# A change to a kernel

A Trainium2 kernel in raw Bass. Each change is traced through the code before it is run; then its result is given, and at the end why.

## The inputs

From the reference program:

~~~python
kernel_name = 'mk_seq_preln_d1_jaxref_r4_c3c013'
~~~

The reference program's inputs, by name, type and shape:

~~~text
L0_attn_x: float32 [4, 2048, 512]
L0_attn_time_maa_k: float32 [1, 1, 512]
L0_attn_time_maa_v: float32 [1, 1, 512]
L0_attn_time_maa_r: float32 [1, 1, 512]
L0_attn_time_maa_g: float32 [1, 1, 512]
L0_attn_time_decay: float32 [32, 1]
L0_attn_time_faaaa: float32 [32, 1]
L0_attn_Wr: float32 [512, 512]
L0_attn_Wk: float32 [512, 512]
L0_attn_Wv: float32 [512, 512]
L0_attn_Wg: float32 [512, 512]
L0_attn_Wo: float32 [512, 512]
L0_attn_gamma: float32 [512]
L0_attn_beta: float32 [512]
L0_ffn_W0: float32 [2048, 512]
L0_ffn_bias0: float32 [2048]
L0_ffn_W1: float32 [512, 2048]
L0_ffn_bias1: float32 [512]
~~~

## The kernel

This version passes the check below. Parts that the changes do not touch are left out, as marked.

~~~python
from contextlib import ExitStack
import numpy as np
import concourse.bass as bass
from concourse import mybir
F32, F16, I32, U16 = mybir.dt.float32, mybir.dt.float16, mybir.dt.int32, mybir.dt.uint16
ALU = mybir.AluOpType
ACT = mybir.ActivationFunctionType
AX = mybir.AxisListType
P = 128
C = 512
H, N = 32, 16
G = C // P
HID = 2048
Q = 64
BT, NT = 256, 2
NCH = BT // Q
# ... lines 17 to 19 left out
RING = 5
# ... lines 21 to 31 left out
def rsqrt_step(eng, k, done, at, x, y, t):
# ... lines 33 to 36 left out
    elif k == 1:
        op = eng.tensor_scalar(y.bitcast(I32), t.bitcast(I32), -1.0, float(RSQRT_MAGIC), ALU.mult, ALU.add)
# ... lines 39 to 42 left out
    else:
        op = eng.scalar_tensor_tensor(out=y, in0=t, scalar=1.5, in1=y, op0=ALU.add, op1=ALU.mult)
    op.then_inc(done, 1)
PASSES = ((0, 0), (0, 1), (1, 0))
STACK_PER = 16 * 3
STEADY = 3
BY_DMA = STEADY + 1
K_, R_, V_, G_, O_ = range(5)
ORDER = (K_, R_, V_, G_, O_)
PIECES = 8
PREPARED_AT = (("X", "V1", "sc0", "G0", "sc1", "G1", "sc2", "sc3"), ("V1", "sc0", "G0", "sc1", "G1", "sc2", "Wo0", "sc3"))
DIAGONALS = 3
SQRT_BIAS = 0x1FC00000
POW2_PER = 7
def piece(n, place):
# ... lines 58 to 63 stand in the diff
    def sb(name, shape, dt=F32, own=ctx):
        return own.enter_context(nc.sbuf_tensor(name, shape, dt))
    def ps(name, shape, dt=F32):
        return ctx.enter_context(nc.psum_tensor(name, shape, dt))
    def sem(name):
        return ctx.enter_context(nc.semaphore(name))
    maas = [a[f"L0_attn_time_maa_{m}"] for m in "krvg"]
    weights = [a[f"L0_attn_W{m}"] for m in "krvgo"]
    decay, bonus, gamma, beta = (a[f"L0_attn_{v}"] for v in ("time_decay", "time_faaaa", "gamma", "beta"))
    W0, W1 = a["L0_ffn_W0"], a["L0_ffn_W1"]
    def x_rows(x, n):
        return x[NT * n:NT * n + NT, :, :].rearrange("t p c -> p t c")
    ident = sb("ident", [P, P])
    WT = sb("WT", [P, 5, 2, G, C], F16)
    rho = sb("rho", [P, 5])
    f_rho = sb("f_rho", [P, PIECES + 1])
    f_scl = sb("f_scl", [P, PIECES + 1])
    f_sum = sb("f_sum", [P, 2 * PIECES])
    f_most = sb("f_most", [P, 1])
    ring = sb("ring", [P, RING, 2, 2 * C], F16)
    hT = sb("hT", [P, NH, BT], F16)
# ... lines 85 to 91 stand in the diff
    wsf = sb("wsf", [P, G])
    flag = sb("flag", [P, nb + 1])
    gam = sb("gam", [P, G])
    bet = sb("bet", [P, G])
    gn_eps = sb("gn_eps", [P, 1])
    half_rho_g = sb("half_rho_g", [P, 1])
    out_scale = sb("out_scale", [P, 1])
    b0 = sb("b0", [P, NH])
    b1 = sb("b1", [P, C])
    xa = sb("xa", [P, NT, C])
    bn = sb("bn", [P, NT, 6])
    mv = sb("mv", [P, 2, NT, 2])
    rs_a, rs_r, rs_t = (sb(f"rs_{c}", [P, 2 * (NT + NT * H)]) for c in "art")
    rs_n = sb("rs_n", [P, 2, NT])
    xnT = sb("xnT", [P, G, BT + 1])
    dx = sb("dx", [P, G, BT])
    mixf = sb("mixf", [P, 2, G, BT])
# ... lines 109 to 114 stand in the diff
    s_ident, s_const, s_maa, s_tin, s_b = (sem(f"s_{v}") for v in ("ident", "const", "maa", "tin", "b"))
    s_xa, s_st, s_kx, s_rx = (sem(f"s_{v}") for v in ("xa", "st", "kx", "rx"))
    s_raw = [sem(f"s_raw{t}") for t in range(PIECES)]
    s_phT = [sem(f"s_phT{t}") for t in range(PIECES)]
    s_stash = [sem(f"s_stash{t}") for t in range(PIECES)]
    s_psq, s_pm, s_pall, s_pscl, s_ptr, s_phi, s_plo, s_diag, s_minus = (
        sem(f"s_{v}") for v in ("psq", "pm", "pall", "pscl", "ptr", "phi", "plo", "diag", "minus"))
    s_ones = sem("s_ones")
    s_xr = [sem(f"s_xr{t}") for t in range(2)]
    s_vbd = [sem(f"s_vbd{t}") for t in range(NT)]
    s_w = [sem(f"s_w{t}") for t in range(RING)]
    s_e0, s_n, s_x, s_t = (sem(f"s_{v}") for v in ("e0", "n", "x", "t"))
# ... lines 127 to 132 left out
    s_vh, s_vl, s_vw, s_vwh, s_vwl, s_kN, s_tg, s_gT = (
        sem(f"s_{v}") for v in ("vh", "vl", "vw", "vwh", "vwl", "kN", "tg", "gT"))
    s_sc, s_am, s_ah, s_al, s_av, s_in, s_kv, s_km, s_S, s_wsf, s_Sh, s_Sl, s_yi, s_y = (
        sem(f"s_{v}") for v in ("sc", "am", "ah", "al", "av", "in", "kv", "km", "S", "wsf", "Sh", "Sl", "yi", "y"))
# ... lines 137 to 141 left out
    ROWS, HEADS, LATER = range(3)
    EDGES = (0, NT, NT + NT * H, 2 * NT + NT * H)
# ... lines 144 to 150 left out
    def has(n):
        first = ROWS if n + 1 < nb else HEADS if n <= nb else LATER
        last = LATER if n >= 2 else HEADS if n >= 1 else ROWS
        return first, last
    def of_rows(first, last):
        return slice(int(first > ROWS), 1 + int(last == LATER))
    def dve_row_var(eng, n):
        first, last = has(n)
        if first == ROWS:
            eng.wait_ge(s_bn, 2 * NT * (n + 2))
        if last == LATER:
            eng.wait_ge(s_fbn, 2 * NT * (n - 1))
        at = of_rows(first, last)
        eng.tensor_scalar(rs_a[:, :].rearrange("p (k c) -> p k c", k=2)[:, at, 0:NT], mv[:, at, :, 1], LN_EPS, None,
                          ALU.add).then_inc(s_va, 1)
    def powers(n):
        return RSQRT_STEPS * (n + 1 + int(n > nb))
    def dve_power_half(eng, n, k):
        first, last = has(n)
        if k == 0:
            eng.wait_ge(s_va, n + 2)
            if first <= HEADS <= last:
                eng.wait_ge(s_gn, n)
        at = slice(EDGES[first], EDGES[last + 1])
        rsqrt_step(eng, k, s_rs, powers(n), rs_a[:, at], rs_r[:, at], rs_t[:, at])
    def dve_last_powers(eng, kind):
# ... lines 177 to 180 left out
        at = slice(EDGES[kind], EDGES[kind + 1])
# ... lines 182 to 184 left out
        at = of_rows(*has(n))
        eng.wait_ge(s_rs, powers(n) + RSQRT_STEPS)
        eng.scalar_tensor_tensor(out=rs_n[:, at, :], in0=mv[:, at, :, 0], scalar=-1.0,
                                 in1=rs_r[:, :].rearrange("p (k c) -> p k c", k=2)[:, at, 0:NT],
                                 op0=ALU.mult, op1=ALU.mult).then_inc(s_mean, 1)
# ... lines 190 to 193 left out
    def dve_mix(eng, n, m, g):
# ... lines 195 to 200 left out
        last = eng.scalar_tensor_tensor(out=mixf[:, m % 2, g, :], in0=dx[:, g, :], scalar=maa[:, m, g:g + 1],
                                        in1=xnT[:, g, 1:BT + 1], op0=ALU.mult, op1=ALU.add)
        if g == G - 1:
            last.then_inc(s_mix, 1)
# ... lines 205 to 209 left out
    def act_xT(eng, n):
# ... lines 211 to 214 left out
        for t in range(NT):
            eng.wait_ge(s_X, NT * n + t + 1)
            src = T32 if t else B[:, :]
            eng.activation(xnT[:, :, 1 + P * t:1 + P * t + P], src.rearrange("p (g t) -> p g t", g=G),
                           ACT.Copy).then_inc(s_xT, 1)
    def halves(fp32):
        return fp32.bitcast(U16).rearrange("p a (b h) -> p a b h", h=2)
    def act_x_words(eng, n):
        eng.wait_ge(s_xn, NT * (n + 1))
        eng.wait_ge(s_al, 8 * (n - 1))
        for h in range(2):
            eng.activation(x_words[:, h * NT * C:(h + 1) * NT * C].rearrange("p (t c) -> p t c", t=NT),
                           halves(xa[:, :, :])[:, :, :, h], ACT.Copy).then_inc(s_xw, 1)
    def sp_x_words(eng, n):
        eng.wait_ge(s_xw, 2 * (n - BY_DMA + 1))
        eng.wait_ge(s_av, NCH * (n - 1))
        eng.dma_start_transpose(x_wordsT.rearrange("p (k t) -> p k t", t=P), x_words).then_inc(s_xwT, 16)
    def act_x_join(eng, n):
# ... lines 233 to 236 left out
        src = x_wordsT.rearrange("p (h t g k) -> p h g t k", h=2, t=NT, g=G)
        dst = halves(xnT[:, :, 1:BT + 1]).rearrange("p g (t k) h -> p h g t k", t=NT)
        for h in range(2):
            eng.activation(dst[:, h], src[:, h], ACT.Copy).then_inc(s_xT, 1)
# ... lines 241 to 251 left out
    def pe_X(eng, n, t):
        eng.wait_ge(s_xn, NT * n + t + 1)
        dst = T32 if t else B
        for g in range(G):
            tr = eng.transpose(dst[:, rows(g)], xa[:, t, rows(g)], ident[:, :])
        tr.then_inc(s_X, 1)
    def place_of(j):
# ... lines 259 to 262 left out
        return x1[:, 1, :, :].rearrange("p t c -> p (t c)").bitcast(F16)
# ... lines 264 to 267 left out
    def sp_raw(eng, n, j):
        if n == 0:
            source = W0[2 * P * j:2 * P * (j + 1), :]
        else:
            eng.wait_ge(s_stash[j], 32)
            source = W1[:, 2 * P * j:2 * P * (j + 1)]
        if n == 0:
            eng.dma_start(raw_piece(j).rearrange("p (b c) -> p b c", b=2),
                          source.rearrange("(b p) c -> p b c", p=P)).then_inc(s_raw[j], 16)
        else:
            for i in range(2):
                eng.dma_start(raw_piece(j)[:, C * i:C * i + C].rearrange("p (b c) -> p b c", b=G),
                              source[:, P * i:P * i + P].rearrange("(b p) c -> p b c", p=P)).then_inc(s_raw[j], 16)
# ... lines 281 to 285 left out
        eng.activation(squares, raw_piece(j), ACT.Square, accum_out=f_sum[:, q:q + 1]).then_inc(s_psq, 1)
    def dve_power(eng, k, done, at, most, root, scale):
# ... lines 288 to 293 left out
        elif k == 2:
            op = eng.tensor_scalar(root.bitcast(I32), root.bitcast(I32), 1.0, float(SQRT_BIAS), ALU.mult, ALU.add)
# ... lines 296 to 306 left out
    def dve_weight_lo(eng, u, half, src):
        at = 2 * ORDER.index(u) + half
        eng.wait_ge(s_wlo, at)
        two = slice(2 * half, 2 * half + 2)
        eng.scalar_tensor_tensor(out=WT[:, u, 1, two, :], in0=src, scalar=scl[:, u:u + 1],
                                 in1=WT[:, u, 0, two, :], op0=ALU.mult, op1=ALU.subtract).then_inc(s_wlo, 1)
    def dve_factors(eng):
        eng.wait_ge(s_t, 9)
        eng.tensor_tensor(gn_eps[:, :], rho[:, K_:K_ + 1], rho[:, R_:R_ + 1], ALU.mult).then_inc(s_t, 1)
# ... lines 316 to 321 left out
        eng.wait_ge(s_t, 13)
        eng.tensor_scalar(gn_eps[:, :], gn_eps[:, :], GN_EPS * ATT_S ** 2, None, ALU.mult).then_inc(s_t, 1)
        eng.tensor_scalar(half_rho_g[:, :], rho[:, G_:G_ + 1], 0.5 / KS, None, ALU.mult).then_inc(s_t, 1)
        eng.tensor_tensor(out_scale[:, :], rho[:, G_:G_ + 1], rho[:, O_:O_ + 1], ALU.mult).then_inc(s_t, 1)
        eng.wait_ge(s_t, 16)
        eng.tensor_scalar(out_scale[:, :], out_scale[:, :], 1.0 / (KS * YG_S), None, ALU.mult).then_inc(s_t, 1)
        eng.wait_ge(s_t, 17)
    def prepare():
        own = ctx.enter_context(ExitStack())
        raw = sb("raw", [P, 5, G, C], F32, own)
        centring = sb("centring", [P, P], F32, own)
# ... lines 333 to 342 stand in the diff
        en = sb("en", [P, H], F32, own)
        en_mine = sb("en_mine", [P, G, 8], F32, own)
        ec = sb("ec", [P, G], F32, own)
        diag = sb("diag", [P, NT * 8, Q], F32, own)
        tp = (F[:, :, :], own.enter_context(nc.psum_tensor("tp1", [P, 2, C], F32))[:, :, :], Y)
        landed = [own.enter_context(nc.semaphore(f"landed{u}")) for u in range(5)]
        s_tab, s_means, s_sum, s_all, s_tr, s_hi = (
            own.enter_context(nc.semaphore(f"s_{v}")) for v in ("tab", "means", "sum", "all", "tr", "hi"))
        s_scl = [own.enter_context(nc.semaphore(f"s_scl{u}")) for u in ORDER]
# ... lines 352 to 363 stand in the diff
            eng.wait_ge(landed[u], full(u))
            if due(ORDER.index(u)):
                eng.wait_ge(s_sum, ORDER.index(u))
            eng.activation(junk[:, :], raw[:, u, :, :].rearrange("p b c -> p (b c)"), ACT.Square,
                           accum_out=sums[:, u:u + 1]).then_inc(s_sum, 1)
        def pe_mean(eng, u):
            eng.wait_ge(s_means, 1)
            eng.wait_ge(s_sum, ORDER.index(u) + 1)
            if u == R_:
                eng.wait_ge(s_xT, 1)
            if u != K_:
                eng.wait_ge(s_scl[ORDER[ORDER.index(u) - 1]], 1)
            eng.matmul(B[:, u:u + 1], means[:, :], sums[:, u:u + 1], start=True, stop=True).then_inc(s_all, 1)
        def dve_scale(eng, u):
            at = slice(u, u + 1)
# ... lines 379 to 395 left out
        def act_fades(eng):
            eng.wait_ge(s_n, 6)
            eng.activation(wb[:, :], wb[:, :], ACT.Exp).then_inc(s_x, 1)
            eng.activation(wk[:, :], wk[:, :], ACT.Exp).then_inc(s_x, 1)
            eng.activation(ws[:, :], ec[:, :], ACT.Exp, scale=-float(Q)).then_inc(s_x, 1)
        def dve_ep(eng):
            eng.wait_ge(s_e0, 1)
            for p in range(2):
                half = slice(Q * p, Q * p + Q)
                eng.tensor_scalar(ep[half, :], en[half, p:H:2], -1.0, None, ALU.mult).then_inc(s_ep, 1)
        def dve_exponents(eng):
            eng.wait_ge(s_tab, 48)
            eng.tensor_scalar(wb[:, :], en[:, :], ages[:, 0:1], None, ALU.mult).then_inc(s_n, 1)
            eng.tensor_scalar(wk[:, :], en[:, :], ages[:, 1:2], None, ALU.mult).then_inc(s_n, 1)
# ... lines 410 to 417 stand in the diff
                              up[:, :].unsqueeze(2).to_broadcast([P, nq, Q]), ALU.mult).then_inc(s_n, 1)
        def dve_tables(eng, half):
            mine = slice(nq // 2 * half, nq // 2 * (half + 1))
            eng.wait_ge(s_x, nq // 2 * (half + 1))
            eng.tensor_tensor(wmask[:, mine, :], wmask[:, mine, :],
                              after.unsqueeze(1).to_broadcast([P, nq // 2, Q]), ALU.mult).then_inc(s_t, 1)
        def dve_tables_rest(eng):
            dve_tables(eng, 1)
            eng.wait_ge(s_x, nq + 3)
            eng.tensor_scalar(wb[:, :], wb[:, :], ATT_S / STATE_S, None, ALU.mult).then_inc(s_t, 1)
            eng.tensor_scalar(wk[:, :], wk[:, :], STATE_S / KS, None, ALU.mult).then_inc(s_t, 1)
            eng.wait_ge(s_t, 2)
            eng.wait_ge(s_n, 7)
            eng.tensor_tensor(wmask[:, :, :], wmask[:, :, :], diag[:, :, :], ALU.add).then_inc(s_t, 1)
# ... lines 432 to 437 left out
        with nc.Block() as block:
            @block.sync
            def _(eng):
                eng.dma_start(xa[:, :, :], x_rows(x, 0)).then_inc(s_xa, 16)
                eng.dma_start(ident[:, :], consts["ident"]).then_inc(s_ident, 16)
                load(eng, K_)
# ... lines 444 to 446 left out
                load(eng, R_)
# ... lines 448 to 458 left out
            def _(eng):
                eng.wait_ge(s_ident, 16)
                def transposes(u, half):
                    if half == 0:
                        eng.wait_ge(landed[u], full(u))
# ... lines 464 to 468 left out
                    for i in range(2):
                        for b in range(G):
                            dst = tp[at % 3][:, i, rows(b)]
                            src = raw[:, u, b, rows(2 * half + i)]
                            if u == V_:
                                tr = eng.matmul(dst, src, centring[:, :], start=True, stop=True)
                            else:
                                tr = eng.transpose(dst, src, ident[:, :])
                    tr.then_inc(s_tr, 1)
                transposes(K_, 0)
                pe_mean(eng, K_)
                eng.wait_ge(s_scl[K_], 1)
                for t in range(NT):
                    pe_X(eng, 0, t)
                transposes(K_, 1)
                transposes(R_, 0)
                pe_mean(eng, R_)
                transposes(R_, 1)
# ... lines 487 to 496 left out
            def _(eng):
                eng.dma_start(en[:, :], decay.rearrange("h o -> (h o)").partition_broadcast(P)).then_inc(s_tab, 16)
                eng.dma_start(tabs[:, :], consts["tabs"]).then_inc(s_tab, 16)
# ... lines 500 to 504 left out
                eng.dma_start(headmask[:, :], consts["headmask"]).then_inc(s_tin, 16)
                eng.wait_ge(s_tab, 48)
                eng.activation(en[:, :], en[:, :], ACT.Exp).then_inc(s_e0, 1)
                act_exps(eng, 0)
                act_square(eng, K_)
                act_norm(eng, 0)
                act_xT(eng, 0)
                for half in range(2):
                    act_hi(eng, K_, half)
                act_square(eng, R_)
                act_mix_hi(eng, 0, 0)
                act_square(eng, V_)
                for half in range(2):
                    act_hi(eng, R_, half)
# ... lines 519 to 533 left out
            def _(eng):
# ... lines 535 to 545 left out
                dve_scale(eng, K_)
# ... lines 547 to 551 left out
                for half in range(2):
                    dve_lo(eng, K_, half)
                dve_scale(eng, R_)
# ... lines 555 to 558 left out
                for half in range(2):
                    dve_lo(eng, R_, half)
# ... lines 561 to 566 left out
                dve_tables_rest(eng)
        own.close()
    prepare()
    kT = sb("kT", [P, 2, G, BT], F16)
    rT = sb("rT", [P, 2, G, BT], F16)
    kx = sb("kx", [P, 4, G, BT], F16)
    rx = sb("rx", [P, 4, G, BT], F16)
    vbd = sb("vbd", [P, NT, 2, 2, 2, C // 2], F16)
    kN = sb("kN", [P, 2, G, NT, P], F16)
    vN = sb("vN", [P, NT, 2, 2, C // 2], F16)
    vw32 = sb("vw32", [P, C])
    vw = sb("vw", [P, NT, 2, C], F16)
# ... lines 579 to 587 stand in the diff
    gn_s = sb("gn_s", [P, NT, H])
    ygT = sb("ygT", [P, G, BT])
    yg = sb("yg", [P, 2, G, BT], F16)
    f_bn = sb("f_bn", [P, NT, 6])
    xh = sb("xh", [P, NT, C], F16)
    xT = sb("xT", [P, NT, G, P], F16)
    e16 = sb("e16", [P, NT, C], F16)
    minus_one = sb("minus_one", [P, P], F16)
    sc = ps("sc", [P, 2, C])
    x_words = att32[:, :, :].rearrange("p a c -> p (a c)").bitcast(U16)
    x_wordsT = att[:, 0, :, :].rearrange("p a c -> p (a c)").bitcast(U16)
    y_words = ygT[:, :, :].rearrange("p g t -> p (g t)").bitcast(U16)
# ... lines 600 to 605 left out
        return n < nb, 1 <= n <= nb, 2 <= n <= nb + 1, n + 1 < nb, 3 <= n <= nb + 2
    xT_words = xT[:, :, :, :].rearrange("p t g c -> p (t g c)").bitcast(F32)
    mean_of = xT_words[:, 0:P]
    diagonals = [xT_words[:, P * k + P:P * k + 2 * P] for k in range(DIAGONALS)]
    piece_mean = Y[:, 1, 0:PIECES]
    halves_of = [v[:, :, :].rearrange("p t c -> p (t c)") for v in (xh, e16)] + [vw32[:, :].bitcast(F16)]
    def high(q):
        return halves_of[q % PIECES % 3]
    def pe_piece_mean(eng, k):
        eng.wait_ge(s_ones, 1)
        if k == 0:
            eng.wait_ge(s_psq, PIECES)
# ... lines 618 to 624 stand in the diff
    def dve_piece_most(eng):
        eng.wait_ge(s_psq, 2 * PIECES)
        eng.tensor_reduce(f_most[:, :], f_sum[:, PIECES:2 * PIECES], AX.X, ALU.max).then_inc(s_pm, 1)
    def dve_piece_scale(eng, k):
        eng.wait_ge(s_pall, k + 1)
        at = slice(PIECES, PIECES + 1) if k else slice(0, PIECES)
        most = piece_mean[:, 0:1] if k else piece_mean
        for i in range(POW2_PER):
            dve_power(eng, i, s_pscl, POW2_PER * k, most, f_rho[:, at], f_scl[:, at])
    def act_minus_one(eng):
        eng.activation(minus_one[:, :], ident[:, :], ACT.Copy, scale=-1.0).then_inc(s_minus, 1)
# ... lines 636 to 651 left out
    def pe_prepare(eng, n, place):
# ... lines 653 to 664 left out
        for i in range(2):
            for b in range(G):
                at = C * i + P * b
                eng.matmul(F[:, i, rows(b)], raw_piece(q % PIECES)[:, at:at + P], diagonals[k % DIAGONALS],
                           start=(b == 0), stop=False)
            for b in range(G):
                at = C * i + P * b
                mm = eng.matmul(F[:, i, rows(b)], high(q)[:, at:at + P], minus_one[:, :],
                                start=False, stop=(b == G - 1))
        mm.then_inc(s_ptr, 1)
# ... lines 675 to 697 left out
    def pe_project_T(eng, out, w, n, m, half):
        for gg in range(2):
            g = 2 * half + gg
            for i, (a, b) in enumerate(PASSES):
                for kk in range(G):
                    mm = eng.matmul(out[:, gg * BT:(gg + 1) * BT], WT[:, w, a, kk, rows(g)],
                                    mix[:, m % 2, b, kk, :], start=(i == 0 and kk == 0), stop=(i == 2 and kk == G - 1))
        return mm
# ... lines 706 to 708 left out
    def pe_K(eng, n, half):
        if due(n):
            eng.wait_ge(s_am, 8 * (n - 1) + 7 + half)
        pe_project_T(eng, sc[:, half, :], K_, n, 0, half).then_inc(s_pK, 1)
    def pe_R(eng, n, half):
        if half == 0:
            if due(n - 1):
                eng.wait_ge(s_x1, NT * (n - 1))
            pe_project_T(eng, B, R_, n, 1, 0).then_inc(s_pR, 1)
        else:
            if due(NT * n):
                eng.wait_ge(s_y, NT * n)
# ... lines 721 to 727 stand in the diff
            eng.wait_ge(s_pscl, POW2_PER * n + 1)
        for i, (a, b) in enumerate(PASSES):
            for kk in range(G):
                mm = eng.matmul(Y[:, t, :], mix[:, 0, a, kk, rows(t)], WT[:, V_, b, kk, :],
                                start=(i == 0 and kk == 0), stop=(i == 2 and kk == G - 1))
        mm.then_inc(s_pV, 1)
    def pe_yT(eng, n):
        p = n - 1
        if n < nb:
            eng.wait_ge(s_kl, 2 * n + 2)
        else:
            eng.wait_ge(s_am, 8 * nb)
        for t in range(NT):
            eng.wait_ge(s_yn, NT * p + t + 1)
            for g in range(G):
                tr = eng.transpose(sc[:, t, rows(g)], y[:, t, rows(g)], ident[:, :])
            tr.then_inc(s_yT, 1)
    def pe_scores(eng, n, c):
        if c == 0:
            eng.wait_ge(s_kx, STACK_PER * (n + 1))
# ... lines 748 to 765 stand in the diff
        else:
            eng.wait_ge(s_vl, NT * n + 1)
        eng.wait_ge(s_km, NCH * n + 2 * t + 1)
        eng.wait_ge(s_vbd[t], 64 * (n + 1))
        eng.wait_ge(s_al, 8 * n + 4 * t + 4)
        for q in range(16):
# ... lines 772 to 778 stand in the diff
                    else:
                        mm = eng.matmul(pair[:, 0:2 * N], att[:, cc, 1, Q * q:Q * q + Q],
                                        vbd[:, t, cc, 0, :, N * q:N * q + N], start=False, stop=True)
                    if q == 15 and a == 1:
                        mm.then_inc(s_av, 1)
    def pe_from_state(eng, n, t):
        eng.wait_ge(s_km, NCH * n + 2 * t + 2)
        if n == 0 and t == 0:
            eng.wait_ge(s_zero, 2)
        if due(NCH * n + 2 * t + 1):
# ... lines 789 to 800 stand in the diff
                eng.wait_ge(s_xT, NT * (n + 2))
            else:
                eng.wait_ge(s_rl, 2 * n + 2)
            eng.wait_ge(s_vl, NT * n + 2)
        else:
            eng.wait_ge(s_km, NCH * n + 1)
            eng.wait_ge(s_y, NT * n + 1)
        eng.wait_ge(s_vwl, NT * n + t + 1)
        eng.wait_ge(s_vwh, NT * n + t + 1)
        eng.wait_ge(s_kN, 16 * (n + 1))
        for g in range(G):
# ... lines 812 to 820 stand in the diff
        if half == 0:
            pe_mixed(eng, n, 3)
            eng.wait_ge(s_rl, 2 * n + 1)
            if ahead:
                eng.wait_ge(s_xT, NT * (n + 1) + 1)
        else:
            eng.wait_ge(s_gT, 2 * n + 1)
        pe_project_T(eng, B, G_, n, 3, half).then_inc(s_pG, 1)
    def pe_Wo(eng, n, t):
        p = n - 1
        if t == 0:
# ... lines 832 to 838 left out
        for i, (a, b) in enumerate(PASSES):
            for kk in range(G):
                mm = eng.matmul(B[:, :], yg[:, a, kk, rows(t)], WT[:, O_, b, kk, :],
                                start=(i == 0 and kk == 0), stop=(i == 2 and kk == G - 1))
        mm.then_inc(s_Wo, 1)
    def up_place(f, j):
        return Y[:, j % 2, :] if f >= nb - 2 else F[:, j % 2, :]
    def pe_up(eng, n, j):
        f = n - 2
        use = UNITS * f + j
# ... lines 849 to 853 left out
        elif f == nb - 2:
            eng.wait_ge(s_y, NT * nb)
# ... lines 856 to 861 left out
        for i in range(2):
            for a in range(2):
                for kk in range(G):
                    mm = eng.matmul(up_place(f, j)[:, i * BT:(i + 1) * BT],
                                    ring[:, use % RING, i, a * C + kk * P:a * C + (kk + 1) * P], xT[:, :, kk, :],
                                    start=(kk == 0 and a == 0), stop=(kk == G - 1 and a == 1))
        mm.then_inc(s_up, 1)
# ... lines 869 to 871 left out
    def pe_last_down(eng):
        f = nb - 1
        eng.wait_ge(s_h, NH * nb)
        for t, at, width, count in LAST_PARTS:
            for j in range(4, 8):
# ... lines 877 to 879 left out
                for i in range(2):
                    k = 2 * j + i
                    for a in range(2):
                        mm = eng.matmul(last_place(t, at, width), hT[:, k, rows(t)],
                                        ring[:, use % RING, i, a * C + at:a * C + at + width],
                                        start=False, stop=(k == NH - 1 and a == 1))
            mm.then_inc(s_dn, count)
    def pe_down_of_last(eng, j):
        f = nb - 1
        use = UNITS * f + 8 + j
        eng.wait_ge(s_w[use % RING], 16 * (use // RING + 1))
        eng.wait_ge(s_h, NH * f + 2 * j + 2)
        for i in range(2):
            k = 2 * j + i
            for t, at, width, _ in LAST_PARTS:
# ... lines 895 to 898 left out
                for a in range(2):
                    mm = eng.matmul(last_place(t, at, width), hT[:, k, rows(t)],
                                    ring[:, use % RING, i, a * C + at:a * C + at + width],
                                    start=(k == 0 and a == 0), stop=False)
        mm.then_inc(s_dn, 1)
    def pe_down(eng, f, j):
# ... lines 905 to 907 left out
        use = UNITS * f + 8 + j
# ... lines 909 to 911 left out
        for i in range(2):
            k = 2 * j + i
            for t in range(NT):
# ... lines 915 to 918 left out
                for a in range(2):
                    mm = eng.matmul(F[:, t, :], hT[:, k, rows(t)], ring[:, use % RING, i, a * C:(a + 1) * C],
                                    start=(k == 0 and a == 0), stop=(k == NH - 1 and a == 1))
        mm.then_inc(s_dn, 1)
# ... lines 923 to 1044 left out
    def dve_lo(eng, projected, dst, half):
        g2 = slice(2 * half, 2 * half + 2)
        return eng.scalar_tensor_tensor(out=dst[:, 1, g2, :], in0=projected.rearrange("p (g t) -> p g t", g=2),
                                        scalar=1.0 / KS, in1=dst[:, 0, g2, :], op0=ALU.mult, op1=ALU.subtract)
# ... lines 1049 to 1051 left out
    def dve_R_lo(eng, n, half):
        eng.wait_ge(s_rh, 2 * n + half + 1)
        dve_lo(eng, T32 if half else B[:, :], rT, half).then_inc(s_rl, 1)
    def dve_variance(eng, n, t):
        eng.wait_ge(s_sq, NT * n + t + 1)
        eng.tensor_reduce(gn_s[:, t, :], by_head(ysq[:, :]), AX.X, ALU.add).then_inc(s_gs, 1)
    def dve_head_var(eng, n):
        eng.wait_ge(s_gs, NT * n + NT)
        eng.tensor_scalar(rs_a[:, NT:NT + NT * H], gn_s[:, :, :].rearrange("p t h -> p (t h)"), 1.0 / N, gn_eps[:, 0:1],
                          ALU.mult, ALU.add).then_inc(s_gn, 1)
    def dve_normalized(eng, n, t):
        if t == 0:
            eng.wait_ge(s_rs, powers(n + 2))
        at = NT + H * t
        eng.tensor_tensor(by_head(y[:, t, :]), by_head(y[:, t, :]),
                          rs_r[:, at:at + H].unsqueeze(2).to_broadcast([P, H, N]), ALU.mult).then_inc(s_yn, 1)
    def dve_gated(eng, n):
        eng.wait_ge(s_af, G * (n + 1))
        for half in range(2):
            g2 = slice(2 * half, 2 * half + 2)
            eng.tensor_tensor(ygT[:, g2, :], ygT[:, g2, :], gT[:, gate_at(n, half), :, :], ALU.mult).then_inc(s_yg, 1)
    def dve_residual(eng, n, t):
        eng.wait_ge(s_xr[n % 2], 16 * (n // 2 + 1))
        eng.wait_ge(s_Wo, NT * n + t + 1)
        eng.scalar_tensor_tensor(out=x1[:, n % 2, t, :], in0=B[:, :], scalar=out_scale[:, 0:1],
                                 in1=x1[:, n % 2, t, :], op0=ALU.mult, op1=ALU.add).then_inc(s_x1, 1)
# ... lines 1078 to 1080 left out
    def dve_vw(eng, n, t):
# ... lines 1082 to 1086 left out
        eng.tensor_tensor(by_head(vw32[:, :]), by_head(Y[:, t, :]), wk[:, :].unsqueeze(2).to_broadcast([P, H, N]),
                          ALU.mult).then_inc(s_vw, 1)
    def dve_V_lo(eng, n, t):
        eng.wait_ge(s_vh, NT * n + t + 1)
        for p in range(2):
            last = eng.scalar_tensor_tensor(
                out=vN[:, t, 1, p, :].rearrange("p (q d) -> p q d", d=N),
                in0=Y[:, t, :].rearrange("p (q a d) -> p a q d", a=2, d=N)[:, p], scalar=1.0 / KS,
                in1=vN[:, t, 0, p, :].rearrange("p (q d) -> p q d", d=N), op0=ALU.mult, op1=ALU.subtract)
        last.then_inc(s_vl, 1)
    def dve_weigh(eng, n, c):
        for x in range(2):
            eng.wait_ge(s_sc, 8 * n + 2 * c + x + 1)
            if due(8 * n + 2 * c - 1 + x):
                eng.wait_ge(s_al, 8 * n + 2 * c - 1 + x)
            eng.tensor_tensor(att32[:, x, :], sc[:, x, :], wmask[:, 8 * x:8 * x + 8, :].rearrange("p q i -> p (q i)"),
                              ALU.mult).then_inc(s_am, 1)
    def dve_weights_lo(eng, n, c):
        for x in range(2):
            eng.wait_ge(s_ah, 8 * n + 2 * c + x + 1)
            eng.tensor_tensor(att[:, c % 2, 1, C * x:C * x + C], att32[:, x, :], att[:, c % 2, 0, C * x:C * x + C],
                              ALU.subtract).then_inc(s_al, 1)
    def dve_state(eng, n, c):
        eng.wait_ge(s_kv, NCH * n + c + 1)
# ... lines 1111 to 1118 stand in the diff
            eng.scalar_tensor_tensor(out=dst, in0=src, scalar=flag[:, n + 1:n + 2], in1=mask,
                                     op0=ALU.mult, op1=ALU.mult).then_inc(s_km, 1)
        eng.wait_ge(s_km, NCH * n + c + 1)
        fading = ws
        if c == NCH - 1:
            eng.wait_ge(s_wsf, n + 1)
            fading = wsf
        if due(NCH * n + c):
            eng.wait_ge(s_Sl, NCH * n + c)
# ... lines 1128 to 1135 stand in the diff
        at = gate_at(n, half)
        eng.scalar_tensor_tensor(out=gT[:, at, :, :], in0=gT[:, at, :, :], scalar=1.0,
                                 in1=B[:, :].rearrange("p (g t) -> p g t", g=2),
                                 op0=ALU.add, op1=ALU.mult).then_inc(s_gT, 1)
    def dve_take_y(eng, n, t):
        eng.wait_ge(s_in, NCH * n + 2 * t + 2)
# ... lines 1142 to 1153 stand in the diff
        eng.wait_ge(s_ylo, NT * n + t + 1)
        eng.tensor_tensor(dst, halves[:, :, :, 0, :], sums, ALU.add).then_inc(s_y, 1)
    def dve_f_stats(eng, f):
        eng.wait_ge(s_x1, NT * (f + 1))
        for t in range(NT):
            eng.bn_stats(f_bn[:, t, :], x1[:, f % 2, t, :]).then_inc(s_fbn, 1)
        for t in range(NT):
            eng.wait_ge(s_fbn, 2 * NT * f + t + 1)
            eng.bn_aggr(mv[:, 1, t, :], f_bn[:, t, :]).then_inc(s_fbn, 1)
    def dve_e(eng, f):
        eng.wait_ge(s_dn, 8 * (f + 1))
        for t in range(NT):
            if due(NT * (f - 1) + t + 1):
                eng.wait_ge(s_o, NT * (f - 1) + t + 1)
            eng.scalar_tensor_tensor(out=e16[:, t, :], in0=F[:, t, :], scalar=f_rho[:, PIECES:PIECES + 1], in1=b1[:, :],
                                     op0=ALU.mult, op1=ALU.add).then_inc(s_e, 1)
    def dve_last_e(eng):
        f = nb - 1
        left = 4
        for i, (t, at, width, count) in enumerate(LAST_PARTS):
# ... lines 1174 to 1176 left out
            part = slice(at, at + width)
            eng.scalar_tensor_tensor(out=e16[:, t, part], in0=last_place(t, at, width),
                                     scalar=f_rho[:, PIECES:PIECES + 1],
                                     in1=b1[:, part], op0=ALU.mult, op1=ALU.add).then_inc(s_e, 1)
            eng.wait_ge(s_e, NT * f + i + 1)
            eng.tensor_tensor(x1[:, f % 2, t, part], e16[:, t, part], x1[:, f % 2, t, part], ALU.add).then_inc(s_o, 1)
# ... lines 1183 to 1207 left out
        for half in range(2):
# ... lines 1209 to 1264 left out
    def dve_step(eng, n):
# ... lines 1266 to 1280 left out
        if n <= nb + 1:
# ... lines 1282 to 1285 left out
            if n == 0:
                dve_weight_lo(eng, O_, 0, Y)
# ... lines 1288 to 1394 left out
    def act_project_hi(eng, projected, at, dst, half, src, made):
        eng.wait_ge(projected, at)
        eng.activation(dst[:, 0, 2 * half:2 * half + 2, :], src.rearrange("p (g t) -> p g t", g=2), ACT.Copy,
# ... lines 1398 to 1403 left out
    def act_R_hi(eng, n, half):
        if due(n) and half == 0:
            eng.wait_ge(s_rx, STACK_PER * n)
            eng.wait_ge(s_in, NCH * n)
        act_project_hi(eng, s_pR, 2 * n + half + 1, rT, half, T32 if half else B[:, :], s_rh)
    def act_V_hi(eng, n, t):
# ... lines 1410 to 1412 left out
        eng.activation(vN[:, t, 0, :, :].rearrange("p a (q d) -> p a q d", d=N),
                       Y[:, t, :].rearrange("p (q a d) -> p a q d", a=2, d=N), ACT.Copy, scale=1.0 / KS).then_inc(s_vh, 1)
    def act_vw_hi(eng, n, t):
        if due(NCH * n):
            eng.wait_ge(s_kv, NCH * n)
        eng.wait_ge(s_vw, NT * n + t + 1)
        eng.activation(vw[:, t, 0, :], vw32[:, :], ACT.Copy).then_inc(s_vwh, 1)
    def act_gated(eng, n):
# ... lines 1421 to 1423 left out
        for g in range(G):
            dst = ygT[:, g, :].rearrange("p (t i) -> p t i", t=NT)
            eng.activation(dst, dst if y_by_dma(n) else sc[:, :, rows(g)], ACT.Identity, bias=bet[:, g:g + 1],
                           scale=gam[:, g:g + 1]).then_inc(s_af, 1)
    def act_y_words(eng, n):
        eng.wait_ge(s_yn, NT * (n + 1))
        eng.wait_ge(s_ygl, NT * n)
        for h in range(2):
            eng.activation(y_words[:, h * NT * C:(h + 1) * NT * C].rearrange("p (t c) -> p t c", t=NT),
                           halves(y[:, :, :])[:, :, :, h], ACT.Copy).then_inc(s_yw, 1)
    def act_y_join(eng, n):
        eng.wait_ge(s_ywT, 16 * (n + 2 - STEADY))
        src = y_wordsT.rearrange("p (h t g k) -> p h g t k", h=2, t=NT, g=G)
        dst = halves(ygT[:, :, :]).rearrange("p g (t k) h -> p h g t k", t=NT)
        for h in range(2):
            eng.activation(dst[:, h], src[:, h], ACT.Copy).then_inc(s_yT, 1)
    def act_gated_hi(eng, n):
# ... lines 1441 to 1443 left out
        for t in range(NT):
            eng.activation(yg[:, 0, :, rows(t)], ygT[:, :, rows(t)], ACT.Copy).then_inc(s_ygh, 1)
    def act_weights_hi(eng, n, c):
        if due(NCH * n + c - 1):
            eng.wait_ge(s_av, NCH * n + c - 1)
        for x in range(2):
            eng.wait_ge(s_am, 8 * n + 2 * c + x + 1)
            eng.activation(att[:, c % 2, 0, C * x:C * x + C], att32[:, x, :], ACT.Copy).then_inc(s_ah, 1)
    def act_state_hi(eng, n, c):
        eng.wait_ge(s_S, NCH * n + c + 1)
        if due(NCH * n + c):
            eng.wait_ge(s_in, NCH * n + c)
        eng.activation(Shl[:, (c + 1) % 2, 0, :], S[:, :], ACT.Copy).then_inc(s_Sh, 1)
# ... lines 1457 to 1465 left out
    def act_square(eng, n, t):
        eng.wait_ge(s_y, NT * n + t + 1)
# ... lines 1468 to 1474 left out
        at = EDGES[LATER]
# ... lines 1476 to 1551 left out
    def act_step(eng, n):
# ... lines 1553 to 1559 left out
        squares = ygT[:, :, :].rearrange("p g t -> p (g t)").bitcast(F16)[:, 0:2 * C]
# ... lines 1561 to 1678 left out
    def pool_gated_lo(eng, n):
        for t in range(NT):
            eng.wait_ge(s_ygh, NT * n + t + 1)
            eng.tensor_tensor(yg[:, 1, :, rows(t)], ygT[:, :, rows(t)], yg[:, 0, :, rows(t)],
                              ALU.subtract).then_inc(s_ygl, 1)
    def pool_state_lo(eng, n, c):
        eng.wait_ge(s_Sh, NCH * n + c + 1)
        b = (c + 1) % 2
        eng.tensor_tensor(Shl[:, b, 1, :], S[:, :], Shl[:, b, 0, :], ALU.subtract).then_inc(s_Sl, 1)
    def pool_o(eng, f):
        for t in range(NT):
            eng.wait_ge(s_e, NT * f + t + 1)
            eng.tensor_tensor(x1[:, f % 2, t, :], e16[:, t, :], x1[:, f % 2, t, :], ALU.add).then_inc(s_o, 1)
    def pool_step(eng, n):
# ... lines 1693 to 1695 left out
        if att_n:
            for t in range(NT):
                eng.wait_ge(s_vwh, NT * n + t + 1)
                eng.tensor_tensor(vw[:, t, 1, :], vw32[:, :], vw[:, t, 0, :], ALU.subtract).then_inc(s_vwl, 1)
        if tail and not y_by_dma(n - 1):
            pool_gated_lo(eng, n - 1)
        if att_n:
            for c in range(NCH):
# ... lines 1704 to 1718 left out
    def sp_stack(eng, dst, src, which, landed):
        for i in range(3):
            eng.dma_start(dst[i:P:4, :, :, :], src[:, PASSES[i][which], :, :]).then_inc(landed, 16)
    def sp_kx(eng, n):
        if due(8 * n):
            eng.wait_ge(s_sc, 8 * n)
        eng.wait_ge(s_kl, 2 * n + 2)
        sp_stack(eng, kx, kT, 0, s_kx)
    def sp_k_tokens(eng, n):
        if due(NCH * n):
            eng.wait_ge(s_kv, NCH * n)
        eng.wait_ge(s_kl, 2 * n + 2)
        eng.dma_start_transpose(kN[:, :, :, :, :].rearrange("p a g t c -> p (a g t) c"),
# ... lines 1732 to 1738 left out
    def sp_rx(eng, n):
        eng.wait_ge(s_rl, 2 * n + 2)
        sp_stack(eng, rx, rT, 1, s_rx)
# ... lines 1742 to 1744 left out
    def sp_vbd(eng, n, t):
        eng.wait_ge(s_vl, NT * n + t + 1)
        if due(NCH * (n - 1) + 2 * t + 2):
            eng.wait_ge(s_av, NCH * (n - 1) + 2 * t + 2)
        for c in range(2):
            for p in range(2):
                eng.dma_start(vbd[Q * p:Q * p + Q, t, c, :, p, :], vN[Q * c:Q * c + Q, t, :, p, :]).then_inc(s_vbd[t], 16)
    def sp_steady(eng, n, ahead):
        use = UNITS * (n - 2) - 4 + RING - 1
# ... lines 1754 to 1785 left out
        use = UNITS * (n - 2) - 4 + RING - 1
# ... lines 1787 to 1861 left out
    with nc.Block() as block:
# ... lines 1863 to 1881 left out
        def _(eng):
            eng.memset(mean_of, 1.0 / P).then_inc(s_ones, 1)
            eng.memset(S[:, :], 0.0).then_inc(s_zero, 1)
            eng.memset(Shl[:, 0, :, :].rearrange("p a c -> p (a c)").bitcast(F32), 0.0).then_inc(s_zero, 1)
# ... lines 1886 to 1888 left out
            for n in steps:
                pool_step(eng, n)
def build(nc, a, consts, wd, out):
    tiles = lambda v: v.rearrange("b (t p) c -> (b t) p c", p=P)
    ntok = a["L0_attn_x"].shape[0] * a["L0_attn_x"].shape[1]
    with ExitStack() as ctx:
        program(nc, ctx, a, consts, tiles(a["L0_attn_x"]), tiles(out), wd, ntok // BT)
_INS = ['L0_attn_x', 'L0_attn_time_maa_k', 'L0_attn_time_maa_v', 'L0_attn_time_maa_r', 'L0_attn_time_maa_g',
        'L0_attn_time_decay', 'L0_attn_time_faaaa', 'L0_attn_Wr', 'L0_attn_Wk', 'L0_attn_Wv', 'L0_attn_Wg',
        'L0_attn_Wo', 'L0_attn_gamma', 'L0_attn_beta', 'L0_ffn_W0', 'L0_ffn_bias0', 'L0_ffn_W1', 'L0_ffn_bias1']
def constants():
# ... lines 1900 to 1913 stand in the diff
    from concourse.bass_utils import run_bass_kernel_spmd
    nc = bacc.Bacc("TRN2", target_bir_lowering=False, num_devices=1)
    arrays, aps, consts = {}, {}, {}
    for name in _INS:
        v = np.ascontiguousarray(inputs[name])
        arrays[f"in_{name}"] = v
        aps[name] = nc.dram_tensor(f"in_{name}", v.shape, mybir.dt.from_np(v.dtype), kind="ExternalInput").ap()
    for name, v in constants().items():
        v = np.ascontiguousarray(v)
        arrays[f"const_{name}"] = v
        consts[name] = nc.dram_tensor(f"const_{name}", v.shape, mybir.dt.from_np(v.dtype), kind="ExternalInput").ap()
    shape = inputs["L0_attn_x"].shape
    wd = nc.dram_tensor("w_dram", (UNITS, P, 4 * C), F16, kind="Internal").ap()
# ... lines 1927 to 1930 left out
~~~

## The check

Each version is built for the chip and then run in the instruction-level simulator with its race detector on. The run must end, and the outputs must be finite and agree with the reference within bounds. A version can fail by a data race, a semaphore race, a deadlock, NaN or inf, wrong values, a read of memory that it has not written, or a refusal by the build. The simulator fills memory that was never written with NaN and refuses most reads of bytes that still belong to an earlier tile. The race detector takes semaphore waits and drains, with what follows from them, as order. Queue order serves between TensorE's matmuls and transposes, except in the row-tile case below; on another engine it does not order a compute instruction's write after an earlier compute instruction's read, whatever the distance. It also counts as data races, when nothing orders them, two engines on one PSUM bank and 32-partition quadrant, reads included; two matmuls from different row tiles of one tiling mode into one bank and quadrant; and two Pool instructions in which different Q7 cores both read or both write the same 16 partitions, the cores being counted from each operand's start partition. A wait on an engine's compute instruction covers its earlier compute instructions. Most reads of SBUF or PSUM bytes last written under another tensor's name are refused, padding included.

## Change 1, to the kernel above

~~~diff
--- before.py
+++ after.py
@@ -58,6 +58,9 @@
     return PIECES * n + PREPARED_AT[n].index(place) if n < 2 and place in PREPARED_AT[n] else None
 def rows(t):
     return slice(P * t, P * t + P)
+def rows_of(g, p):
+    half = p if g < 2 else 1 - p
+    return slice(Q * half, Q * half + Q)
 def by_head(ap):
     return ap.rearrange("p (h d) -> p h d", h=H)
 def program(nc, ctx, a, consts, x, out, wd, nb):
@@ -85,7 +88,7 @@
     x1 = sb("x1", [P, 2, NT, C])
     maa = sb("maa", [P, 4, G])
     wmask = sb("wmask", [P, NT * 8, Q])
-    headmask = sb("headmask", [P, P])
+    headmask = sb("headmask", [P, 4 * N])
     wb = sb("wb", [P, H])
     wk = sb("wk", [P, H])
     ws = sb("ws", [P, G])
@@ -109,6 +112,9 @@
     mix = sb("mix", [P, 2, 2, G, BT], F16)
     B = ps("B", [P, C])
     YT = ps("YT", [P, 3, C])
+    BY_PARITY = YT[:, :, :].rearrange("p b c -> p (b c)").rearrange("p (k s c) -> p k s c", k=2, s=3)
+    FROM_STATE = BY_PARITY[:, :, 0, :]
+    FROM_CHUNK = BY_PARITY[:, :, 1:3, :].rearrange("p k s c -> p k (s c)")
     Y = YT[:, 0:2, :]
     T32 = YT[:, 2, :]
     F = ps("F", [P, 2, C])
@@ -333,10 +339,10 @@
         junk = sb("junk", [P, G * C], F32, own)
         sums = sb("sums", [P, 5], F32, own)
         means = sb("means", [P, P], F32, own)
-        tabs = sb("tabs", [P, 3 * Q + 2 + 8], F32, own)
+        tabs = sb("tabs", [P, 3 * Q + 2 + 16], F32, own)
         dist, after, same = (tabs[:, Q * k:Q * k + Q] for k in range(3))
         ages = tabs[:, 3 * Q:3 * Q + 2]
-        mine = tabs[:, 3 * Q + 2:3 * Q + 10]
+        mine = tabs[:, 3 * Q + 2:3 * Q + 18].rearrange("p (x h) -> p x h", x=2)
         ep = sb("ep", [P, NT * 8], F32, own)
         up = sb("up", [P, NT * 8], F32, own)
         un = sb("un", [P, H], F32, own)
@@ -352,12 +358,17 @@
         s_ep = own.enter_context(nc.semaphore("s_ep"))
         nq = NT * 8
         def full(u):
-            return 16 * G if u in (K_, R_) else 16
+            return 16 * (G + 2) if u in (K_, R_) else 16
         def load(eng, u):
             if u in (K_, R_):
                 source = weights[u].rearrange("(b q e) c -> b e q c", b=G, q=4)
                 for b in range(G):
-                    eng.dma_start(raw[:, u, b, :], source[b]).then_inc(landed[u], 16)
+                    if b < 2:
+                        eng.dma_start(raw[:, u, b, :], source[b]).then_inc(landed[u], 16)
+                    else:
+                        for p in range(2):
+                            at = rows_of(b, p)
+                            eng.dma_start(raw[at, u, b, :], source[b][N * p:N * p + N]).then_inc(landed[u], 16)
             else:
                 eng.dma_start(raw[:, u, :, :], weights[u].rearrange("(b p) c -> p b c", p=P)).then_inc(landed[u], 16)
         def act_square(eng, u):
@@ -410,8 +421,9 @@
             for p in range(2):
                 half = slice(Q * p, Q * p + Q)
                 eng.tensor_copy(up[half, :], un[half, p:H:2]).then_inc(s_n, 1)
-            eng.tensor_tensor(en_mine[:, :, :], en[:, :].rearrange("p (g h) -> p g h", g=G),
-                              mine.unsqueeze(1).to_broadcast([P, G, 8]), ALU.mult).then_inc(s_n, 1)
+            eng.tensor_tensor(en_mine[:, :, :].rearrange("p (x g) h -> p x g h", x=2),
+                              en[:, :].rearrange("p (x g h) -> p x g h", x=2, g=2),
+                              mine.unsqueeze(2).to_broadcast([P, 2, 2, 8]), ALU.mult).then_inc(s_n, 1)
             eng.wait_ge(s_n, 5)
             eng.tensor_reduce(ec[:, :], en_mine[:, :, :], AX.X, ALU.add).then_inc(s_n, 1)
             eng.tensor_tensor(diag[:, :, :], same.unsqueeze(1).to_broadcast([P, nq, Q]),
@@ -579,9 +591,9 @@
     gT = sb("gT", [P, 3, 2, BT])
     att32 = sb("att32", [P, 2, C])
     att = sb("att", [P, 2, 2, 2 * C], F16)
-    kv = sb("kv", [P, C])
-    S = sb("S", [P, C])
-    Shl = sb("Shl", [P, 2, 2, C], F16)
+    kv = sb("kv", [P, C // 2])
+    S = sb("S", [P, C // 2])
+    Shl = sb("Shl", [P, 2, 2, C // 2], F16)
     yi = sb("yi", [P, C])
     ysq = yi
     y = sb("y", [P, NT, C])
@@ -618,7 +630,7 @@
             eng.wait_ge(s_wlo, 9)
             sums = f_sum[:, 0:PIECES]
         else:
-            eng.wait_ge(s_yi, NT)
+            eng.wait_ge(s_y, NT)
             eng.wait_ge(s_pm, 1)
             sums = f_most[:, :]
         eng.matmul(piece_mean[:, 0:1] if k else piece_mean, mean_of, sums, start=True, stop=True).then_inc(s_pall, 1)
@@ -721,7 +733,7 @@
             pe_project_T(eng, T32, R_, n, 1, 1).then_inc(s_pR, 1)
     def pe_V(eng, n, t):
         if due(NT * n):
-            eng.wait_ge(s_yi if t else s_y, NT * n)
+            eng.wait_ge(s_y, NT * n)
         elif t == 0:
             eng.wait_ge(s_wlo, 9)
         if t == 1 and n < 2:
@@ -748,18 +760,19 @@
             eng.wait_ge(s_rx, STACK_PER * (n + 1))
             if due(n) and not y_by_dma(n - 1):
                 eng.wait_ge(s_af, G * n)
-        for x in range(2):
-            if c:
-                eng.wait_ge(s_am, 8 * n + 2 * (c - 1) + x + 1)
-            for gg in range(2):
-                g = 2 * x + gg
-                for q in range(4):
+        if c:
+            eng.wait_ge(s_am, 8 * n + 2 * c)
+        for gg in range(2):
+            for q in range(4):
+                for x in range(2):
                     for p in range(2):
-                        head = slice(Q * p, Q * p + Q)
+                        g = 2 * x + gg
+                        head = rows_of(g, p)
                         mm = eng.matmul(sc[Q * p:Q * p + Q, x, gg * BT + Q * q:gg * BT + Q * q + Q],
                                         kx[head, q, g, Q * c:Q * c + Q], rx[head, q, g, Q * c:Q * c + Q],
                                         start=True, stop=True)
-            mm.then_inc(s_sc, 1)
+                    if gg == 1 and q == 3:
+                        mm.then_inc(s_sc, 1)
     def pe_att_v(eng, n, t):
         if t:
             eng.wait_ge(s_y, NT * n + 1)
@@ -772,7 +785,7 @@
             at = 4 * N * (q % 8)
             for a in range(2):
                 for cc in range(2):
-                    pair = YT[Q * cc:Q * cc + Q, 2 * (q // 8), at:at + 4 * N]
+                    pair = FROM_CHUNK[Q * cc:Q * cc + Q, q // 8, at:at + 4 * N]
                     if a == 0:
                         mm = eng.matmul(pair, att[:, cc, 0, Q * q:Q * q + Q], vbd[:, t, cc, :, :, N * q:N * q + N],
                                         start=True, stop=False)
@@ -789,12 +802,16 @@
             eng.wait_ge(s_Sl, NCH * n + 2 * t + 1)
         for g in range(G):
             for i, (a, b) in enumerate(PASSES):
-                for cc in range(2):
-                    at = P * t + Q * cc
-                    mm = eng.matmul(Y[Q * cc:Q * cc + Q, 1, rows(g)], rT[:, a, g, at:at + Q],
-                                    Shl[:, cc, b, rows(g)], start=(i == 0), stop=(i == 2))
-                    if g == G - 1 and i == 2:
-                        mm.then_inc(s_in, 1)
+                for p in range(2):
+                    for cc in range(2):
+                        at = P * t + Q * cc
+                        mm = eng.matmul(FROM_STATE[Q * cc:Q * cc + Q, p, Q * g:Q * g + Q],
+                                        rT[rows_of(g, p), a, g, at:at + Q], Shl[rows_of(g, p), cc, b, Q * g:Q * g + Q],
+                                        start=(i == 0), stop=(i == 2))
+                        if g == G - 1 and i == 2 and p == 1:
+                            mm.then_inc(s_in, 1)
+    def kv_place(c):
+        return Y[:, 1, C // 2:C] if c % 2 else T32[:, 0:C // 2]
     def pe_kv(eng, n, t, ahead):
         if t == 0:
             if ahead:
@@ -812,9 +829,11 @@
             for i, (a, b) in enumerate(PASSES):
                 for cc in range(2):
                     part = slice(Q * cc, Q * cc + Q)
-                    dst = Y[:, 1, rows(g)] if cc else T32[:, rows(g)]
-                    mm = eng.matmul(dst, kN[part, a, g, t, :], vw[part, t, b, rows(g)],
-                                    start=(i == 0), stop=(i == 2))
+                    for p in range(2):
+                        row = rows_of(g, p)
+                        mm = eng.matmul(kv_place(cc)[row, Q * g:Q * g + Q], kN[part, a, g, t, row],
+                                        vw[part, t, b, rows(g)].rearrange("p (q a d) -> p a q d", a=2, d=N)[:, p],
+                                        start=(i == 0), stop=(i == 2))
                     if g == G - 1 and i == 2:
                         mm.then_inc(s_kv, 1)
     def pe_G(eng, n, half, ahead):
@@ -1111,8 +1130,8 @@
         if due(NCH * n + c):
             eng.wait_ge(s_S, NCH * n + c)
         dst = kv[:, :].rearrange("p (g c) -> p g c", g=G)
-        src = (Y[:, 1, :] if c % 2 else T32).rearrange("p (g c) -> p g c", g=G)
-        mask = headmask[:, :].unsqueeze(1).to_broadcast([P, G, P])
+        src = kv_place(c).rearrange("p (g c) -> p g c", g=G)
+        mask = headmask[:, :].unsqueeze(1).to_broadcast([P, G, 4 * N])
         if c < NCH - 1:
             eng.tensor_tensor(dst, src, mask, ALU.mult).then_inc(s_km, 1)
         else:
@@ -1128,8 +1147,9 @@
         else:
             eng.wait_ge(s_zero, 1)
         for g in range(G):
-            last = eng.scalar_tensor_tensor(out=S[:, rows(g)], in0=S[:, rows(g)], scalar=fading[:, g:g + 1],
-                                            in1=kv[:, rows(g)], op0=ALU.mult, op1=ALU.add)
+            at = slice(Q * g, Q * g + Q)
+            last = eng.scalar_tensor_tensor(out=S[:, at], in0=S[:, at], scalar=fading[:, g:g + 1],
+                                            in1=kv[:, at], op0=ALU.mult, op1=ALU.add)
         last.then_inc(s_S, 1)
     def dve_gate(eng, n, half):
         eng.wait_ge(s_tg, 2 * n + half + 1)
@@ -1142,12 +1162,14 @@
         eng.wait_ge(s_av, NCH * n + 2 * t + 2)
         if due(NT * n + t):
             eng.wait_ge(s_gs, NT * n + t)
-        eng.tensor_tensor(by_head(yi[:, :]), by_head(Y[:, 1, :]), wb[:, :].unsqueeze(2).to_broadcast([P, H, N]),
+        eng.tensor_tensor(yi[:, :].rearrange("p (k a d) -> p a k d", a=2, d=N),
+                          FROM_STATE.rearrange("p a (k d) -> p a k d", d=N),
+                          wb[:, :].rearrange("p (k a) -> p a k", a=2).unsqueeze(3).to_broadcast([P, 2, H // 2, N]),
                           ALU.mult).then_inc(s_yi, 1)
         eng.wait_ge(s_yi, NT * n + t + 1)
         if due(NT * n):
             eng.wait_ge(s_yT, NT * n)
-        halves = YT[:, 0:3:2, :].rearrange("p k (q b d) -> p k q b d", q=8, b=2)
+        halves = FROM_CHUNK.rearrange("p k (q b d) -> p k q b d", q=8, b=2)
         dst = y[:, t, :].rearrange("p (k q d) -> p k q d", k=2, q=8)
         sums = yi[:, :].rearrange("p (k q d) -> p k q d", k=2, q=8)
         eng.tensor_tensor(sums, halves[:, :, :, 1, :], sums, ALU.add).then_inc(s_ylo, 1)
@@ -1900,14 +1922,14 @@
     r = np.arange(P)
     i, j = np.arange(Q)[None, :], (r % Q)[:, None]
     same_head = (r[:, None] // N == r[None, :] // N).astype(np.float32)
-    spread = 32 * (r % 4) + N * (r // Q) + r % Q // 4
+    own = 2 * (r % 4)[:, None] + np.stack([r // Q, 1 - r // Q], 1)
     return {
         "ident": np.eye(P, dtype=np.float32),
         "centring": (np.eye(P) - same_head / N).astype(np.float32),
-        "headmask": same_head[spread],
+        "headmask": ((r % 4)[:, None] == np.arange(4 * N)[None, :] // N).astype(np.float32),
         "tabs": np.concatenate([
             np.maximum(i - j - 1, 0), (i > j) * ATT_S, (i == j) * ATT_S, -(r % Q)[:, None], -(Q - 1 - r % Q)[:, None],
-            2 * (r % 4)[:, None] + r[:, None] // Q == np.arange(8)[None, :]], 1).astype(np.float32),
+            (own[:, :, None] == np.arange(8)[None, None, :]).reshape(P, 16)], 1).astype(np.float32),
     }
 def kernel(**inputs):
     import concourse.bacc as bacc
~~~

### Trace

1. Hunks in order.
- `rows_of(g, p)`: a 64-partition half, `p` for g<2, `1-p` for g≥2.
- `headmask` shrinks to [128, 64].
- New views of `YT` (banks b0, b1, b2): `BY_PARITY`, `FROM_STATE`, `FROM_CHUNK`.
- `tabs` grows 8 columns; `mine` is [P,2,8].
- `full`/`load`: K and R load with 6 DMAs; `landed[u]` target 96.
- `en_mine` multiply becomes 4-D.
- `kv`, `S`, `Shl` halve to 256 columns.
- `pe_piece_mean` k=1 and `pe_V` wait on `s_y` in place of `s_yi`.
- `pe_scores`: loops reordered, x innermost but one; wait on `s_am` merged; `s_sc` incs moved.
- `pe_att_v` writes `FROM_CHUNK`.
- `pe_from_state` splits by p, K=64, writes `FROM_STATE`.
- `kv_place`; `pe_kv` splits by p.
- `dve_state`, `dve_take_y` read the new views.
- Constants: `headmask`, `own`.

2. The views. Flat `YT` is 1536 columns; k=2, s=3 gives c=256. `FROM_STATE`: k=0 columns 0..255 (b0), k=1 columns 768..1023 (b1 upper half). `FROM_CHUNK`: k=0 columns 256..767 (b0 upper, b1 lower), k=1 columns 1024..1535 (b2). `kv_place(1)` = `Y[:,1,256:512]` = 768..1023, aliasing `FROM_STATE` k=1; `kv_place(0)` = 1024..1279, aliasing `FROM_CHUNK` k=1. Before the change the same aliasing held for `Y[:,1]` and `T32`, bank-wide.

3. Loads. b=0,1 one DMA each, b=2,3 two each: 6×16 = 96 = `16*(G+2)`. `source[b]` is [32 e, 4 q, 512]; `[N*p:N*p+N]` is 16×4 = 64 rows, matching `raw[at]`. Partition r = 4e+q holds channel 32q+e: head 2q + (e//16). For b≥2, parity p lands in half 1−p. `own` gives column 0 = 2(r%4)+r//64, column 1 the flipped parity; `en` as (x g h) has x = g//2, so flipped rows serve g=2,3. Consistent; `s_n` counts are unchanged.

4. `pe_scores`, row tiles and banks. Output bank is `sc[:, x]`, partitions 64p. x=0: g=gg, p=0 uses row tile 0 → quadrants 0-1 of bank 0; p=1 row tile 64 → quadrants 2-3. x=1: p=0 uses row tile 64 → bank 1 quadrants 0-1; p=1 row tile 0. Each bank×quadrant is written from one row tile only. Every matmul has start and stop, so cleared bits do not matter. Waits: c≥1 needs `s_am ≥ 8n+2c`, both weighs of chunk c−1; that is the stronger of the two old waits. `s_sc` incs twice per chunk, at (gg=1,q=3,x=0) and x=1. `dve_weigh` x=0 then reads bank 0 while PE may write bank 1 only. Closed.

5. `pe_att_v` banks. `at = 64*(q%8)`, width 64. q=0..3: flat 256..511 (b0); q=4..7: 512..767 (b1); q=8..15: b2. No output crosses a bank. `att[:, ...]` spans 128 partitions, K=128, 64 columns. Each group (q, cc) finishes before the next `start=True` on that bank and quadrant, as a loops inside q. The starts clear bits but not data, and `pe_from_state` opens its groups with its own start.

6. `pe_from_state`, row tiles. Output `FROM_STATE[64cc.., p, 64g..]`: bank b0 for p=0, b1 for p=1; quadrants by cc. The row tile is `rows_of(g,p)`. For p=0, cc=0: g=0,1 use partitions 0..63; g=2,3 use 64..127. So b0 quadrants 0-1 receive matmuls from row tile 0 (g=1, i=2) and then from row tile 64 (g=2, i=0), all 64×64 tiles, one tiling mode. Sequence at the boundary: g=1,i=2: (p0,cc0), (p0,cc1) row 0 → b0; (p1,cc0), (p1,cc1) row 64 → b1. Then g=2,i=0: (p0,cc0) row 64 → b0 quadrants 0-1; (p0,cc1) row 64 → b0; (p1,cc0) row 0 → b1 quadrants 0-1, two matmuls after a row-64 write to b1 quadrants 0-1 by (p1,cc0) of g=1, with others between.

7. Is anything ordering these? The printed loop has no wait inside; the only inc is `s_in` at g=3. The Trainium skill, PSUM — Partial Sum Buffer, states that different row tiles may not access one bank at once and that software must synchronise them. The check takes queue order between TensorE's matmuls and transposes, except for two matmuls from different row tiles of one tiling mode into one bank and quadrant. One possible implied order: g=2 (p0,cc0) uses PE tile (row 64, column 0), the same tile that g=1 (p1,cc0) used, and that is queue order within a row tile; but g=1 (p1,cc0) on row 64 is itself not ordered after g=1 (p0,cc0) on row 0, since that pair crosses row tiles. The chain therefore does not close. No semaphore or drain lies between the row-0 write and the row-64 write to b0 quadrants 0-1. This meets the check's listed race: two matmuls from different row tiles of one tiling mode into one bank and quadrant. It arises at n=0, t=0 on every schedule.

8. Accumulation bits in `pe_from_state`. Open groups at once: (p, cc) in four distinct bank×quadrant regions, so no start clears a live group. Values would be right. Both `s_in` incs fall at g=3, i=2, p=1, twice per call as before.

9. `pe_kv`. Row tile is `part` (cc); output bank b2 for cc=0, b1 for cc=1; partitions `rows_of(g,p)`. Within the call each bank has one row tile. Across calls: cc=1 writes b1 from row tile 64 in 64×64 mode, and `pe_from_state` writes b1 from both row tiles. `pe_from_state` waits `s_km ≥ 4n+2t+2`, which follows `s_kv`, so it is after kv. The next `pe_kv` t=1 waits `s_y ≥ 2n+1`, after `dve_take_y`. t=0 waits `s_vl`, after V, after `s_y`. Ordered. The moving operand `vw[...][:, p]` is [64, 4, 16], columns (q d), and the `headmask` keeps q == r%4. `pe_att_v` writes b1 now too and waits only `s_km ≥ 4n+2t+1`; `dve_state` c=2t+1 reads b1 at `kv_place(1)`. Could PE write b1 (q=4..7) while DVE reads it? The wait for `4n+2t+2` stands only in `pe_from_state`. The order of `pe_att_v` against `pe_from_state` in the PE step is left out. Its `s_al ≥ 8n+4t+4` wait is on DVE instructions whose order against `dve_state` is also left out. A possible second bank conflict; undecided.

10. `dve_take_y`. `yi` as (k a d): head 2k+a, k = 4g+q, matching `FROM_STATE` column 64g+16q; `wb` rearranged alike. One PSUM input per instruction, 3 free dims plus partition in the first, legal 4-D `halves` slices. It waits `s_in` and `s_av`. `s_y` waits in `pe_V` and `pe_piece_mean` cover the later reads of b1 lower half; `s_y` incs once per t as `s_yi` does.

11. Space only shrinks, apart from 32 bytes in `tabs`. `Shl` memset as fp32 remains whole words.

12. Weighing. Shapes, counts and values are consistent. The fault certain on printed lines is step 7: at the g=1→g=2 turn in `pe_from_state`, `rows_of` flips the row tile writing the same bank and quadrants with no wait or drain. The step 9 conflict is only possible and of the same class. The forecast is a data race, unless the detector treats the intervening matmuls as order.

Verdict before the run: it fails with a data race (chance of passing: 22 in 100).

### Result

The version failed with a data race.

~~~text
PsumBankConflict: PSUM bank conflict (core 0): PE WRITE(YT) and the earlier DVE READ(YT) both use PSUM bank 2, partitions 0-31, and nothing orders them: the earlier instruction is DVE instruction #165 and engine PE is only synchronized with DVE instructions through #164.
Prior Instruction I-32479 : DVE TensorTensor wait:S[s_S]>=1 out=[dt.float32@kv_set:[[256, 128], [1, 256]]] in=[dt.float32@YT_set+768:[[1536, 128], [1, 256]], dt.float32@headmask_set:[[64, 128], [0, 4], [1, 64]]] op=AluOpType.mult  update:S[s_km]++1
Current Instruction I-3308 :  PE Matmult out=[dt.float32@YT_set+512:[[1536, 64], [1, 64]]] in=[dt.float16@vbd_set+64:[[4096, 128], [256, 4], [1, 16]], dt.float16@att_set+256:[[4096, 128], [1, 64]]] start_tensor_calc=True stop_tensor_calc=False tile_size=(128, 64) tile_position=(0, 0) 
~~~

## Trying a fix

Step 9 suspected this: `pe_att_v` (t=0, q=4) writes YT+512 while `dve_state` c=1, DVE #165, reads YT+768; its wait stops at `2 * t + 1`, so #164. It needs the second `s_km`. Step 7's bank sharing in `pe_from_state` needs one row half per bank.

~~~diff
--- before.py
+++ after.py
@@ -779,5 +779,5 @@
         else:
             eng.wait_ge(s_vl, NT * n + 1)
-        eng.wait_ge(s_km, NCH * n + 2 * t + 1)
+        eng.wait_ge(s_km, NCH * n + 2 * t + 2)
         eng.wait_ge(s_vbd[t], 64 * (n + 1))
         eng.wait_ge(s_al, 8 * n + 4 * t + 4)
@@ -806,5 +806,5 @@
                     for cc in range(2):
                         at = P * t + Q * cc
-                        mm = eng.matmul(FROM_STATE[Q * cc:Q * cc + Q, p, Q * g:Q * g + Q],
+                        mm = eng.matmul(FROM_STATE[Q * cc:Q * cc + Q, p ^ (g // 2), Q * g:Q * g + Q],
                                         rT[rows_of(g, p), a, g, at:at + Q], Shl[rows_of(g, p), cc, b, Q * g:Q * g + Q],
                                         start=(i == 0), stop=(i == 2))
@@ -1163,8 +1163,13 @@
         if due(NT * n + t):
             eng.wait_ge(s_gs, NT * n + t)
-        eng.tensor_tensor(yi[:, :].rearrange("p (k a d) -> p a k d", a=2, d=N),
-                          FROM_STATE.rearrange("p a (k d) -> p a k d", d=N),
-                          wb[:, :].rearrange("p (k a) -> p a k", a=2).unsqueeze(3).to_broadcast([P, 2, H // 2, N]),
-                          ALU.mult).then_inc(s_yi, 1)
+        heads = yi[:, :].rearrange("p (k a d) -> p a k d", a=2, d=N)
+        state = FROM_STATE.rearrange("p a (k d) -> p a k d", d=N)
+        for x in range(2):
+            ks = slice(8 * x, 8 * x + 8)
+            for p in range(2):
+                last = eng.tensor_tensor(heads[:, p, ks, :], state[:, p ^ x, ks, :],
+                                         wb[:, 16 * x + p:16 * x + 16:2].unsqueeze(2).to_broadcast([P, 8, N]),
+                                         ALU.mult)
+        last.then_inc(s_yi, 1)
         eng.wait_ge(s_yi, NT * n + t + 1)
         if due(NT * n):
~~~

The later count puts both state reads before any chunk write. `pe_kv` signals both halves in one call, so a deadlock is unlikely, though the step order is left out. Keying the bank by row half leaves b0 to row tile 0 and b1 to row tile 64; `dve_take_y` reads the flipped halves with four products and one `s_yi`. The new risk is a slip in those slices, or a further hidden race. Chance of passing: 77 in 100.

The patched version passed the check.

The run confirms the patched version as a whole, not run on a chip; neither the longer wait nor the row-half hunk was tried alone. The wait cures the reported conflict, and also holds q=0..3, which write only b0: q=4..7 write the shared bank, so it could stand before q=4. "so #164" is false: four `S` updates stand between the instruction raising `s_km` to 1 and #165, so another wait covers #164.

## Why change 1 failed

The Trainium skill, PSUM — Partial Sum Buffer, decides it: two engines on one bank and quadrant at once collide, disjoint columns included. On a chip that raises `PSUM_COLLISION` and mostly gives the reader wrong data. Before the change `pe_att_v` wrote only b0 and b2, so the first `s_km` sufficed; `pe_from_state` wrote b1 and held the `+ 2` wait.

The trace in hindsight. Step 12 ranked step 7 first and called the step 9 conflict "only possible"; that conflict is the one reported. Step 9 named the pair and the short wait but rested on left-out lines; the result settles that neither `s_al` nor `pe_from_state` covers the read.

Step 6 miscounts: "two matmuls after a row-64 write to b1" is four matmuls after, with three between.

The row-tile fault of step 7 is absent from the patched version, where `p ^ (g // 2)` picks the bank, one row tile per bank in `pe_from_state`. It is likely real; it was not run alone.

To carry over. When a change repacks PSUM views so that a matmul lands in a new bank, list every other engine's access to that bank in the quadrants that the matmul writes, disjoint columns included, and recount the matmul's waits against each.
